# A change to a kernel

A Trainium2 kernel in raw Bass. Each change is traced through the code before it is run; then its result is given, and at the end why.

## The inputs

The reference program's inputs, by name, type and shape:

~~~text
x: float32 [2, 1024, 256]
ctx_1024: float32 [2, 154, 256]
mask_SxS_bc0: bool [1024, 1024]
L0_xattn_Wq: float32 [256, 256]
L0_xattn_Wk: float32 [256, 256]
L0_xattn_Wv: float32 [256, 256]
L0_xattn_hist_W: float32 [256, 512]
L0_xattn_hist_b: float32 [512]
L0_xattn_hist_ln_g: float32 [512]
L0_xattn_hist_ln_b: float32 [512]
L0_xattn_ctx_W1: float32 [512, 128]
L0_xattn_ctx_b1: float32 [128]
L0_xattn_ctx_W2: float32 [128, 1]
L0_xattn_ctx_b2: float32 [1]
L0_xattn_kg_W1: float32 [512, 256]
L0_xattn_kg_b1: float32 [256]
L0_xattn_kg_ln_g: float32 [256]
L0_xattn_kg_ln_b: float32 [256]
L0_xattn_kg_W2: float32 [256, 144]
L0_xattn_kg_b2: float32 [144]
L0_xattn_proj_W: float32 [256, 256]
L0_xattn_proj_b: float32 [256]
L0_ffn_norm_w: float32 [256]
L0_ffn_w_macro: float32 [4, 256]
L0_ffn_w_micro: float32 [4, 2, 256]
L0_ffn_w1: float32 [8, 512, 256]
L0_ffn_w2: float32 [8, 256, 512]
~~~

## The kernel

This version passes the check below. Parts that the changes do not touch are left out, as marked.

~~~python
from contextlib import ExitStack
import concourse.bass as bass
from concourse import mybir
ALU = mybir.AluOpType
ACT = mybir.ActivationFunctionType
F32 = mybir.dt.float32
F32R = mybir.dt.float32r
BF16 = mybir.dt.bfloat16
X = mybir.AxisListType.X
P = 128
B, T, D = 2, 1024, 256
H, HD = 16, 16
DC = D // P
NT = B * T // P
TB = T // P
LPAD, RPAD = 3, 1
W = LPAD + T + RPAD
TAPS = 9
S2, CW = 77, 512
NCT = 4
UH = 8
NU = 2 * B
GH = 4
NG = NU * UH // GH
QB = 512
NQB = T // QB
VW = HD + 1
KROWS = 3 * HD
MROW = 2 * KROWS
BIG = 1.0e30
E, F, GROUPS = 8, 512, 4
FC = F // P
NB = B * T // QB
LOOPS = 2
LN_EPS, RMS_EPS, TOP_EPS = 1e-5, 1e-6, 1e-9
VEC = {}
_at = 0
for _name, _n in (("proj_b", D), ("norm_w", D), ("hist_b", CW), ("hist_g", CW), ("hist_beta", CW),
                  ("ctx_b1", CW // 4), ("ctx_W2", CW // 4), ("ctx_b2", 1), ("kg_b1", D), ("kg_g", D),
                  ("kg_beta", D), ("kg_b2", H * TAPS)):
    VEC[_name] = (_at, _at + _n)
    _at += _n
NVEC = _at
NKEEP = VEC["norm_w"][1]
class Steps:
    def __init__(self, engine, sem):
        self.engine, self.sem, self.n = engine, sem, 0
    def mark(self, ins):
        ins.then_inc(self.sem, 1)
        self.n += 1
        return self.n
    def link(self, ins):
        self.mark(ins)
        self.engine.wait_ge(self.sem, self.n)
def qblock_items():
    return [(qb, kt) for qb in range(NQB) for kt in range((qb + 1) * QB // P)]
ITEMS = qblock_items()
NI = len(ITEMS)
CHUNKS = [(h, qt, c) for h in range(GH) for qt in range(TB) for c in range((qt * P) // QB + 1)]
def chunk_column(qt, c):
    return qt if c == 0 else TB + qt - QB // P
def build(nc, x, ctxT, hist_W, ctx_W1, kg_W1, kg_W2, Wq, Wk, Wv, proj_W, vecs, wrT, w1T, w2T, mask, out,
          debug=None):
    kern_d = nc.dram_tensor("kern_scratch", (B, H * TAPS), F32, kind="Internal").ap()
    qs_d = nc.dram_tensor("q_parts_scratch", (2, NU, P, 3, T), F32, kind="Internal").ap()
    ks_d = nc.dram_tensor("k_parts_scratch", (2, NU, P, W), F32, kind="Internal").ap()
    ao_d = nc.dram_tensor("attn_scratch", (B * T, D), F32, kind="Internal").ap()
    qk_d = nc.dram_tensor("general_qk_scratch", (2, NU * P, W), F32, kind="Internal").ap()
    v_d = nc.dram_tensor("general_v_scratch", (B * H, P, TB, HD), F32, kind="Internal").ap()
    oh_d = nc.dram_tensor("general_out_scratch", (B * H, P, TB, HD), F32, kind="Internal").ap()
    x1_d = nc.dram_tensor("residual_scratch", (B * T, D), F32, kind="Internal").ap()
    with ExitStack() as whole:
        def sem(name):
            return whole.enter_context(nc.semaphore(name))
        def keep(name, shape, dt=F32):
            return whole.enter_context(nc.sbuf_tensor(name, shape, dt))
        ident = keep("ident", [P, P])
        vkeep = keep("vkeep", [P, NKEEP])
        ones = keep("ones", [P, 1])
        const_ready = sem("const_ready")
        vkeep_in = sem("vkeep_in")
        with ExitStack() as two:
            def sb2(name, shape, dt=F32):
                return two.enter_context(nc.sbuf_tensor(name, shape, dt))
            qT = sb2("qT", [P, NU, W])
            kT = sb2("kT", [P, NU, W])
            vaug = sb2("vaug", [P, NT * H * VW + 32])
            vaug_t = vaug[:, 0:NT * H * VW].rearrange("p (t h e) -> p t h e", t=NT, h=H)
            mask_flag = sb2("mask_flag", [1, 1], mybir.dt.int32)
            kerP = sb2("kerP", [P, NU, TAPS])
            block1(nc, sem, ident, ones, vkeep, const_ready, vkeep_in, qT, kT, vaug, vaug_t, kerP,
                   kern_d, x, ctxT, hist_W, ctx_W1, kg_W1, kg_W2, Wq, Wk, Wv, vecs, mask, mask_flag)
            if debug and debug("b1", locals()):
                return
            other_mask = nc.values_load(mask_flag[0:1, 0:1], min_val=0, max_val=P)
            with nc.If(other_mask > 0):
                general_attention(nc, sem, ident, qT, kT, vaug_t, mask, kern_d, qk_d, v_d, oh_d, ao_d)
            with nc.Else():
                block2(nc, sem, ident, qT, kT, vaug, vaug_t, kerP, qs_d, ks_d, ao_d)
        if debug and debug("b2", locals()):
            return
        block3(nc, sem, ident, vkeep, x, ao_d, x1_d, proj_W, wrT, w1T, w2T, out)
def block1(nc, sem, ident, ones, vkeep, const_ready, vkeep_in, qT, kT, vaug, vaug_t, kerP,
           kern_d, x, ctxT, hist_W, ctx_W1, kg_W1, kg_W2, Wq, Wk, Wv, vecs, mask, mask_flag):
    with ExitStack() as ctx:
        def sb(name, shape, dt=F32):
            return ctx.enter_context(nc.sbuf_tensor(name, shape, dt))
# ... lines 108 to 139 left out
        banks = [ctx.enter_context(nc.psum_tensor(f"work{i}", [P, 512], F32)) for i in range(4)]
        cbank = [ctx.enter_context(nc.psum_tensor(f"ctxb{i}", [P, 512], F32)) for i in range(4)]
# ... lines 142 to 151 left out
        ring = [("xT", c, n) for n in range(4) for c in range(DC)]
        ring += [("qk", which, u, blk) for u in range(NU) for which in range(2) for blk in range(2)]
        ring += [("v", t) for t in range(NT)]
        before = [0, 12, 16, 20, 24, 28, 32, 36]
        block = ctx.enter_context(nc.Block())
        def vec(name, rows):
            a, b = VEC[name]
            return vrow[0:rows, a:b]
        @block.sync
        def _(sp):
# ... lines 162 to 174 left out
            sp.wait_ge(kern_out, 16)
            for u in range(NU):
                b, half = divmod(u, 2)
                row = kern_d[b:b + 1, half * UH * TAPS:(half + 1) * UH * TAPS]
                src = bass.AP(row.tensor, row.offset, [[TAPS, UH], [0, HD], [1, TAPS]])
                sp.dma_start(kerP[:, u, :], src).then_inc(kern_in, 16)
            sp.wait_ge(kern_in, 16 * NU)
        @block.gpsimd
        def _(pool):
# ... lines 184 to 197 left out
        def _(pe):
            pe.wait_ge(const_ready, 2)
            done = [0]
            def take():
# ... lines 202 to 213 left out
                elif item[0] == "qk":
                    _, which, u, blk = item
                    b, half = divmod(u, 2)
                    if i == 8:
                        pe.wait_ge(qkv_in, 48)
                        pe.wait_ge(work_free, 8)
                    t0 = b * T + blk * QB
                    for c in range(DC):
                        last = nc.tensor.matmul(bank[:], (wq, wk)[which][:, c, half * P:(half + 1) * P],
                                                xnT[:, c, t0:t0 + QB], start=(c == 0), stop=(c == DC - 1))
                else:
                    t = item[1]
                    for c in range(DC):
# ... lines 227 to 229 left out
            def ring_to(n):
                while done[0] < n:
                    take()
# ... lines 233 to 264 left out
            for t in range(NCT):
                b, part = divmod(t, 2)
                last = nc.tensor.matmul(cbank[2][0:S2, t:t + 1], awr[0:1, b, part * S2:(part + 1) * S2],
                                        ones[0:1, 0:1], start=True, stop=True)
            last.then_inc(ctx_pe, 1)
            pe.wait_ge(ctx_dve, 8)
            for c in range(CW // P):
                for t in range(NCT):
                    b, part = divmod(t, 2)
                    last = nc.tensor.matmul(cbank[3][:, c * B + b:c * B + b + 1], eh[:, t, c * P:(c + 1) * P],
                                            awc[:, t:t + 1], start=(part == 0), stop=(part == 1))
# ... lines 276 to 293 left out
            last.then_inc(ctx_pe, 1)
            ring_to(len(ring))
        @block.scalar
        def _(act):
            done = [0]
            def take():
# ... lines 300 to 306 left out
                elif item[0] == "qk":
# ... lines 308 to 310 left out
                    dst = (qT, kT)[which][:, u, LPAD + blk * QB:LPAD + (blk + 1) * QB]
                    ins = nc.scalar.mul(dst, bank[:], HD ** -0.5 if which == 0 else 1.0)
                else:
                    t = item[1]
                    ins = nc.scalar.copy(vaug_t[:, t, :, 0:HD], bank[:, 0:D].rearrange("p (h d) -> p h d", d=HD))
                ins.then_inc(work_free, 1)
            def ring_to(n):
                while done[0] < n:
                    take()
# ... lines 320 to 344 left out
            nc.scalar.activation(kp[:], kp[:], ACT.Exp).then_inc(ctx_act, 1)
            ring_to(len(ring))
        @block.vector
        def _(dve):
            s = Steps(dve, dve_steps)
            def compare_mask(a, b_):
                for t in range(a, b_):
                    if t == 0:
                        dve.wait_ge(mask_in, 16)
                        dve.wait_ge(causal_ready, 1)
                    s.link(nc.vector.tensor_tensor(differs[:], mask_words[:, t, :].bitcast(mybir.dt.uint8), causal[:, T - t * P:2 * T - t * P],
                                                   ALU.not_equal))
                    s.link(nc.vector.tensor_reduce(diff_max[:, t:t + 1], differs[:], X, ALU.max))
            for t in range(NT):
                if t % 4 == 0:
# ... lines 360 to 389 left out
            for t in range(NCT):
                last = nc.vector.tensor_tensor(eh[:, t, :], eh[:, t, :], vec("hist_beta", S2), ALU.add)
                s.mark(last) if t < NCT - 1 else last.then_inc(ctx_dve, 1)
            compare_mask(0, 4)
            dve.wait_ge(ctx_pe, 2)
            for t in range(NCT):
                last = nc.vector.tensor_copy(ehT[:, t, :, :].rearrange("p c s -> p (c s)"), cbank[t][:, 0:CW // P * S2])
                s.mark(last) if t < NCT - 1 else last.then_inc(ctx_dve, 1)
            dve.wait_ge(ctx_pe, 3)
            b1 = vec("ctx_b1", S2).unsqueeze(1).to_broadcast([S2, NCT, CW // 4])
            nc.vector.tensor_tensor(ag[:], cbank[0][0:S2, :].rearrange("p (t n) -> p t n", t=NCT), b1,
                                    ALU.add).then_inc(ctx_dve, 1)
            compare_mask(4, TB)
            nc.vector.tensor_reduce(diff_max[:, TB:TB + 1], diff_max[:, 0:TB], X, ALU.max).then_inc(diff_ready, 1)
            dve.wait_ge(ctx_act, 3)
            w2 = vec("ctx_W2", S2).unsqueeze(1).to_broadcast([S2, NCT, CW // 4])
# ... lines 406 to 408 left out
            dve.wait_ge(ctx_pe, 4)
            scores = cbank[1][0:1, 0:NCT * S2].rearrange("p (b s) -> p b s", b=B)
            s.link(nc.vector.tensor_reduce(aws[:, 0:B], scores, X, ALU.max))
            nc.vector.tensor_tensor(awr[:], scores, aws[:, 0:B].unsqueeze(2).to_broadcast([1, B, 2 * S2]),
                                    ALU.subtract).then_inc(ctx_dve, 1)
            dve.wait_ge(flag_ready, 1)
# ... lines 415 to 436 left out
            s.link(nc.vector.tensor_tensor(kpf, cbank[2][0:B, 0:H * TAPS], vec("kg_b2", B), ALU.add))
            s.link(nc.vector.tensor_reduce(ks[:, 0:H], kp[:], X, ALU.max))
            nc.vector.tensor_tensor(kp[:], kp[:], ks[:, 0:H].unsqueeze(2).to_broadcast([B, H, TAPS]),
                                    ALU.subtract).then_inc(ctx_dve, 1)
# ... lines 441 to 447 left out
def newton(nc, s, r, v):
    with ExitStack() as c:
        t = c.enter_context(nc.sbuf_tensor(f"newton{s.n}", [r.shape[0], r.shape[1]], F32))
        s.link(nc.vector.tensor_tensor(t[:], r, r, ALU.mult))
        s.link(nc.vector.tensor_tensor(t[:], t[:], v, ALU.mult))
        s.link(nc.vector.tensor_scalar(t[:], t[:], -0.5, 1.5, ALU.mult, ALU.add))
        s.link(nc.vector.tensor_tensor(r, r, t[:], ALU.mult))
def block2(nc, sem, ident, qT, kT, vaug, vaug_t, kerP, qs_d, ks_d, ao_d):
    with ExitStack() as ctx:
        def sb(name, shape, dt=F32):
            return ctx.enter_context(nc.sbuf_tensor(name, shape, dt))
# ... lines 459 to 463 left out
        K = sb("K", [MROW + 1, 2 * GH, T], F32R)
# ... lines 465 to 485 left out
        spair = [ctx.enter_context(nc.psum_tensor(f"spair{i}", [P, 2, QB], F32)) for i in range(2)]
        ringb = [ctx.enter_context(nc.psum_tensor(f"ring{i}", [P, QB], F32)) for i in range(2)]
        pv = [ctx.enter_context(nc.psum_tensor(f"pv{i}", [P, QB], F32)) for i in range(NQB)]
# ... lines 489 to 504 left out
        def ucol(t, u, t0, shift):
            return t[:, u, LPAD + t0 + shift:LPAD + t0 + shift + QB]
        def stage_ring(g):
            out = []
            nxt = g + 1
            if nxt < NG:
                if nxt % 2 == 0:
                    out.append((0, ("diag", nxt // 2)))
                first = 1 if g >= 0 else 0
                per = -(-len(CHUNKS) // (NI - 2)) if g >= 0 else len(CHUNKS)
                for n, c in enumerate(CHUNKS):
                    out.append((min(first + n // per, NI - 1) if g >= 0 else 0, ("max", nxt, c)))
                out.append((NI, ("turn_m", nxt)))
            if g >= 0:
# ... lines 519 to 523 left out
        rings[NG] = [(0, ("out", NG - 1, 1))]
        def stage_items(g, slot):
            return [it for s_, it in rings[g] if s_ == slot]
        flat = [it for g in range(-1, NG + 1) for s_ in range(NI + 1) for it in stage_items(g, s_)]
        ring_index = {it: n for n, it in enumerate(flat)}
        block = ctx.enter_context(nc.Block())
        @block.sync
        def _(sp):
            def write_parts(u):
                for half in range(2):
                    n = 2 * u + half
                    t0 = half * QB
                    sp.wait_ge(qhi_ready, n + 1)
                    sp.dma_start(qs_d[0, u, :, :, t0:t0 + QB], qhi[:].bitcast(F32)).then_inc(qhi_out, 16)
                    sp.wait_ge(qlo_ready, n + 1)
                    sp.dma_start(qs_d[1, u, :, :, t0:t0 + QB], qlo[:].bitcast(F32)).then_inc(qlo_out, 16)
                    if half == 0:
                        sp.wait_ge(khilo_ready, 2 * u + 2)
                        sp.dma_start(ks_d[0, u], khi[:].bitcast(F32)).then_inc(k_out, 16)
                        sp.dma_start(ks_d[1, u], klo[:].bitcast(F32)).then_inc(k_out, 16)
# ... lines 544 to 559 left out
            def load_q2(g, qb):
                u, h0 = g // 2, GH * (g % 2)
                if g >= 1:
                    sp.wait_ge(s_full, 2 * (NI * (g - 1) + (QB // P if qb == 0 else NI)))
                sp.wait_ge(qlo_out, 32 * (u + 1))
                for h in range(GH):
                    r = HD * (h0 + h)
                    for part in range(2):
                        sp.dma_start(Q2[part * KROWS:(part + 1) * KROWS, qb, h, :].bitcast(F32),
                                     qs_d[1, u, r:r + HD, :, qb * QB:(qb + 1) * QB]).then_inc(q2_in[qb], 16)
            def load_vprev(g):
                b, h0 = g // 4, GH * (g % 4)
                if g >= 1:
                    sp.wait_ge(own_ready, 3 * g)
                for k in range(TB):
                    sp.dma_start(vprev[1:P, k, :, :],
                                 vaug_t[0:P - 1, b * TB + k, h0:h0 + GH, 0:HD]).then_inc(vprev_in, 16)
                    sp.dma_start(vprev[0:1, k, :, :],
                                 vaug_t[P - 1:P, b * TB + max(k - 1, 0), h0:h0 + GH, 0:HD]).then_inc(vprev_in, 16)
            def place_max(g):
                sp.wait_ge(ring_free, ring_index[("turn_m", g)] + 1)
                s0 = GH * (g % 2)
                sp.dma_start(Q1[MROW:MROW + 1, s0:s0 + GH, :].bitcast(F32), mrow[:]).then_inc(mrow_in, 16)
            def write_ao(g, qb):
                n = 2 * g + qb
                sp.wait_ge(ao_ready, n + 1)
                b, h0 = g // 4, GH * (g % 4)
                r0 = b * T + qb * QB
                dst = ao_d[r0:r0 + QB, h0 * HD:(h0 + GH) * HD].rearrange("(k p) d -> p k d", p=P)
                sp.dma_start(dst, ao[:, n % 2, :, :, :].rearrange("p k h d -> p k (h d)")).then_inc(ao_out[n % 2], 16)
# ... lines 590 to 596 left out
            for g in range(NG):
                if g + 1 < NG and g >= 1:
                    load_kq1(g + 1)
                if g >= 1:
                    write_ao(g - 1, 1)
                if g + 1 < NG:
                    load_vprev(g + 1)
                if g % 2 == 0 and g // 2 + 1 < NU:
                    write_parts(g // 2 + 1)
                if g + 1 < NG:
# ... lines 607 to 615 left out
        def _(pool):
            s = Steps(pool, pool_steps)
            nc.gpsimd.tensor_copy(identb[:], ident[:]).then_inc(const2, 1)
            for m in (mask_q, mask_k, first_neg, sumsel):
                s.mark(nc.gpsimd.memset(m[:], 1.0 if m is sumsel else 0.0))
            pool.wait_ge(pool_steps, s.n)
            for h in range(0, 2 * GH, GH):
# ... lines 623 to 669 left out
            for g in range(NG):
                if g % 2 == 0 and g // 2 + 1 < NU:
                    prepare(g // 2 + 1)
                if g + 1 < NG:
                    own_terms(g + 1)
        @block.scalar
        def _(act):
            def round_q(n):
                act.wait_ge(taps_done, n + 1)
                if n:
                    act.wait_ge(qhi_out, 16 * n)
                nc.scalar.copy(qhi[:], qf[:]).then_inc(qhi_ready, 1)
            def exps(g, i, pair):
                n = g * NI + i
                qb, kt = ITEMS[i]
                off = max(0, kt * P - qb * QB)
                act.wait_ge(s_full, 2 * n + pair + 1)
                if n >= 2:
                    act.wait_ge(pv_done, n - 1)
                nc.scalar.activation(Pt[:, n % 2, 2 * pair:2 * pair + 2, off:QB], spair[pair][:, :, off:QB],
                                     ACT.Exp).then_inc(p_ready, 1)
            def turn_out(g, qb):
                act.wait_ge(pv_done, g * NI + (QB // P if qb == 0 else NI))
                if g >= 1:
                    act.wait_ge(ring_full, ring_index[("out", g - 1, qb)] + 1)
                nc.scalar.copy(oT[:, qb, :], pv[qb][:]).then_inc(o_ready, 1)
            def own_exps(g):
                act.wait_ge(dless_ready, g + 1)
                nc.scalar.activation(e01[:, g % 2], e01[:, g % 2], ACT.Exp).then_inc(e01_ready, 1)
            round_q(0)
            round_q(1)
            own_exps(0)
            for g in range(NG):
                for i in range(NI):
                    for pair in range(2):
                        exps(g, i, pair)
                    if i == 1 and g >= 1:
                        turn_out(g - 1, 1)
                    if i == 5:
                        turn_out(g, 0)
                    if g % 2 == 0 and g // 2 + 1 < NU and i in (2, 6):
                        round_q(2 * (g // 2 + 1) + (0 if i == 2 else 1))
                if g + 1 < NG:
                    own_exps(g + 1)
            turn_out(NG - 1, 1)
        @block.tensor
        def _(pe):
            pe.wait_ge(const2, 5)
            def ring_take(it):
                n = ring_index[it]
                bank = ringb[n % 2]
                if n >= 2:
                    pe.wait_ge(ring_free, n - 1)
                if it[0] == "diag":
                    u = it[1]
                    pe.wait_ge(dprod_ready, 4 * (u + 1))
                    for kind in range(2):
                        for k in range(TB):
                            col = (kind * TB + k) * UH
                            last = nc.tensor.matmul(bank[:, col:col + UH], dprod[:, kind, k * P:(k + 1) * P],
                                                    sumsel[:], start=True, stop=True)
                elif it[0] == "max":
                    _, g, (h, qt, c) = it
                    slot = GH * (g % 2) + h
                    if (qt, c) == (0, 0):
                        pe.wait_ge(kq1_in[slot], 64 * (g // 2 + 1))
                    lo, hi = c * QB, min((c + 1) * QB, (qt + 1) * P)
                    ma, mb = max(qt * P - 2, lo), hi
                    masked = mb > ma
                    last = nc.tensor.matmul(bank[:, 0:hi - lo], Q1[0:MROW, slot, qt * P:(qt + 1) * P],
                                            K[0:MROW, slot, lo:hi], start=True, stop=not masked)
                    if masked:
                        o = ma - (qt * P - 2)
                        last = nc.tensor.matmul(bank[:, ma - lo:mb - lo], identb[:], mask_q[:, o:o + mb - ma],
                                                start=False, stop=True)
                elif it[0] == "turn_m":
                    g = it[1]
                    pe.wait_ge(nm_ready, g + 1)
                    last = nc.tensor.transpose(bank[0:GH * TB, 0:P], nm[:].rearrange("p h t -> p (h t)"), ident[:])
                else:
                    _, g, qb = it
                    pe.wait_ge(o_ready, 2 * g + qb + 1)
                    for k in range(4):
                        last = nc.tensor.transpose(bank[:, k * P:(k + 1) * P], oT[:, qb, k * P:(k + 1) * P], ident[:])
                last.then_inc(ring_full, 1)
            def scores(g, i, pair):
                n = g * NI + i
                qb, kt = ITEMS[i]
                q0, q1 = max(kt * P, qb * QB), (qb + 1) * QB
                if n >= 1:
                    pe.wait_ge(p_ready, 2 * (n - 1) + pair + 1)
                if i == 0:
                    pe.wait_ge(mrow_in, 16 * (g + 1))
                if kt == 0:
                    pe.wait_ge(q2_in[qb], 128 * (g + 1))
                ma, mb = max(kt * P, q0), min(kt * P + P + 2, q1)
                masked = mb > ma
                for j in range(2):
                    h = 2 * pair + j
                    slot = GH * (g % 2) + h
                    bank = spair[pair][:, j, :]
                    o = q0 - qb * QB
                    keys = slice(kt * P, (kt + 1) * P)
                    nc.tensor.matmul(bank[:, o:QB], K[:, slot, keys], Q1[:, slot, q0:q1], start=True, stop=False)
                    last = nc.tensor.matmul(bank[:, o:QB], K[0:MROW, slot, keys], Q2[:, qb, h, o:QB],
                                            start=False, stop=not masked)
                    if masked:
                        a, b_ = ma - qb * QB, mb - qb * QB
                        last = nc.tensor.matmul(bank[:, a:b_], identb[:], mask_k[:, ma - kt * P:mb - kt * P],
                                                start=False, stop=True)
                last.then_inc(s_full, 1)
            def weigh(g, i):
                n = g * NI + i
                qb, kt = ITEMS[i]
                off = max(0, kt * P - qb * QB)
                pe.wait_ge(p_ready, 2 * (n + 1))
                if kt == 0 and g >= 1:
                    pe.wait_ge(o_ready, 2 * (g - 1) + qb + 1)
                t = (g // 4) * TB + kt
                for h in range(GH):
                    c0 = (t * H + GH * (g % 4) + h) * VW
                    last = nc.tensor.matmul(pv[qb][32 * h:32 * h + 32, off:QB], vaug[:, c0:c0 + 32],
                                            Pt[:, n % 2, h, off:QB], start=(kt == 0),
                                            stop=(kt == (qb + 1) * QB // P - 1))
                last.then_inc(pv_done, 1)
            for s_ in range(NI + 1):
                for it in stage_items(-1, s_):
                    ring_take(it)
            for g in range(NG):
                for i in range(NI):
                    scores(g, i, 0)
                    scores(g, i, 1)
                    if i:
                        weigh(g, i - 1)
                    for it in stage_items(g, i):
                        ring_take(it)
                weigh(g, NI - 1)
                for it in stage_items(g, NI):
                    ring_take(it)
            for it in stage_items(NG, 0):
                ring_take(it)
        @block.vector
        def _(dve):
            s = Steps(dve, dve_steps)
            def taps(n, steps):
                u, half = divmod(n, 2)
                t0 = half * QB
                if n and 0 in steps:
                    dve.wait_ge(qhi_ready, n)
                    dve.wait_ge(dprod_ready, 2 * n)
                    dve.wait_ge(qlo_ready, n)
                q = [ucol(qT, u, t0, i - 1) for i in range(3)]
                k = [[kerP[:, u, 3 * i + j:3 * i + j + 1] for j in range(3)] for i in range(3)]
                mid = {0: (qf[:, 0, :], qf[:, 0, :]), 1: (q1a[:], q1a[:]), 2: (q2a[:], q2b[:])}
                for step in steps:
                    i, j = 2 - step // 3, step % 3
                    if i == 2:
                        s.mark(nc.vector.tensor_scalar(mid[j][0], q[2], k[2][j], None, ALU.mult))
                    else:
                        src = mid[j][0] if i == 1 else mid[j][1]
                        dst = mid[j][1] if i == 1 else qf[:, j, :]
                        if j == 0:
                            dve.wait_ge(dve_steps, s.n)
                        ins = nc.vector.scalar_tensor_tensor(dst, q[i], k[i][j], src, ALU.mult, ALU.add)
                        if (i, j) == (0, 2):
                            ins.then_inc(taps_done, 1)
                        else:
                            s.mark(ins)
            def low_parts(n):
                dve.wait_ge(qhi_ready, n + 1)
                if n:
                    dve.wait_ge(qlo_out, 16 * n)
                nc.vector.tensor_tensor(qlo[:], qf[:], qhi[:].bitcast(F32), ALU.subtract).then_inc(qlo_ready, 1)
            def ring_give(it):
                n = ring_index[it]
                bank = ringb[n % 2]
                dve.wait_ge(ring_full, n + 1)
                if it[0] == "diag":
                    ins = nc.vector.tensor_copy(d01[:].rearrange("p c t h -> p (c t h)"), bank[:, 0:2 * TB * UH])
                    ins.then_inc(ring_free, 1)
                    dve.wait_ge(ring_free, n + 1)
                    s.mark(nc.vector.tensor_scalar(d01[:, 1, 0, :], d01[:, 1, 0, :], first_neg[:, 0:1], None, ALU.add))
                elif it[0] == "max":
                    _, g, (h, qt, c) = it
                    width = min((c + 1) * QB, (qt + 1) * P) - c * QB
                    col = chunk_column(qt, c)
                    nc.vector.tensor_reduce(mx[:, h, col:col + 1], bank[:, 0:width], X, ALU.max).then_inc(ring_free, 1)
                elif it[0] == "turn_m":
                    g = it[1]
                    if g:
                        dve.wait_ge(mrow_in, 16 * g)
                    nc.vector.tensor_copy(mrow[:], bank[0:GH * TB, 0:P]).then_inc(ring_free, 1)
                else:
                    _, g, qb = it
                    w, rows = g % 2, slice(4 * qb, 4 * qb + 4)
                    o = bank[:].rearrange("p (k h e) -> p k h e", k=4, h=GH)
                    m = 2 * g + qb
                    dve.wait_ge(own_ready, 3 * (g + 1))
                    if m:
                        dve.wait_ge(ao_ready, m)
                    if m >= 2:
                        dve.wait_ge(ao_out[m % 2], 16 * (m // 2))
                    s.mark(nc.vector.tensor_tensor(rl[:], o[:, :, :, HD], esum[:, w, rows, :], ALU.add))
                    ins = nc.vector.tensor_tensor(num[:], o[:, :, :, 0:HD], own[:, w, rows, :, :], ALU.add)
                    ins.then_inc(ring_free, 1)
                    dve.wait_ge(ring_free, n + 1)
                    s.link(nc.vector.reciprocal(rl[:], rl[:]))
                    nc.vector.tensor_tensor(ao[:, m % 2], num[:], rl[:].unsqueeze(3).to_broadcast([P, 4, GH, HD]),
                                            ALU.mult).then_inc(ao_ready, 1)
            def finish_max(g):
                hh = GH * (g % 2)
                dv = [d01[:, k, :, hh:hh + GH] for k in range(2)]
                last = ring_index[("max", g, CHUNKS[-1])]
                dve.wait_ge(ring_free, last + 1)
                dve.wait_ge(dve_steps, s.n)
                hi = (T - QB) // P
                s.link(nc.vector.tensor_tensor(mx[:, :, TB - hi:TB], mx[:, :, TB - hi:TB], mx[:, :, TB:TB + hi], ALU.max))
                for k in range(2):
                    s.link(nc.vector.tensor_tensor(mx[:, :, 0:TB], mx[:, :, 0:TB],
                                                   dv[k].rearrange("p t h -> p h t"), ALU.max))
                if g:
                    dve.wait_ge(ring_full, ring_index[("turn_m", g - 1)] + 1)
                nc.vector.tensor_scalar(nm[:].bitcast(F32R), mx[:, :, 0:TB], -1.0, None, ALU.mult).then_inc(nm_ready, 1)
                dve.wait_ge(nm_ready, g + 1)
                if g >= 2:
                    dve.wait_ge(own_ready, 3 * (g - 1))
                for k in range(2):
                    ins = nc.vector.tensor_tensor(e01[:, g % 2, k], dv[k], nm[:].rearrange("p h t -> p t h"), ALU.add)
                    s.mark(ins) if k == 0 else ins.then_inc(dless_ready, 1)
            dve.wait_ge(const2, 5)
            for half in range(2):
                taps(half, range(9))
                low_parts(half)
            for it in stage_items(-1, 0):
                ring_give(it)
            finish_max(0)
            for it in stage_items(-1, NI):
                ring_give(it)
            for g in range(NG):
                more = g % 2 == 0 and g // 2 + 1 < NU
                n0 = 2 * (g // 2 + 1)
                for i in range(NI):
                    for it in stage_items(g, i):
                        ring_give(it)
                    if more:
                        if i < 2:
                            taps(n0, range(0, 5) if i == 0 else range(5, 9))
                        if i == 3:
                            low_parts(n0)
                        if i in (4, 5):
                            taps(n0 + 1, range(0, 5) if i == 4 else range(5, 9))
                        if i == 7:
                            low_parts(n0 + 1)
                if g + 1 < NG:
                    finish_max(g + 1)
                    for it in stage_items(g, NI):
                        ring_give(it)
            for it in stage_items(NG, 0):
                ring_give(it)
def general_attention(nc, sem, ident, qT, kT, vaug_t, mask, kern_d, qk_d, v_d, oh_d, ao_d):
    HEADS = B * H
    NP2 = NQB * TB
    with ExitStack() as ctx:
        def sb(name, shape, dt=F32):
            return ctx.enter_context(nc.sbuf_tensor(name, shape, dt))
        mask_words = sb("g_mask", [P, TB, T // 4], mybir.dt.int32)
        keep = sb("g_keep", [P, TB, T], BF16)
        drop = sb("g_drop", [P, TB, T], BF16)
        shift = sb("g_shift", [P, 3, P])
        corner = sb("g_corner", [P, 2, P])
        qh, kh = sb("g_q", [HD, T]), sb("g_k", [HD, T])
        vh = sb("g_v", [P, TB, HD])
        taps = sb("g_taps", [P, TAPS])
        band = sb("g_band", [P, 3, P])
        part = sb("g_part", [P, 3, P])
        edge = sb("g_edge", [P, 2, 3, P])
        s0 = sb("g_s0", [P, TB, T + 2])
        sc = sb("g_sc", [P, T])
        pr = sb("g_p", [P, T])
        prT = sb("g_pT", [P, TB, P])
        nmax, total = sb("g_nmax", [P, 1]), sb("g_total", [P, 1])
        oh = sb("g_oh", [P, TB, HD])
        spare = sb("g_spare", [P, 1])
        sbank, cbank, tbank = ([ctx.enter_context(nc.psum_tensor(f"g_{n}bank{i}", [P, QB], F32)) for i in range(2)]
                               for n in ("s", "c", "t"))
        obank = ctx.enter_context(nc.psum_tensor("g_o", [P, QB], F32))
        mask_in, dumped, head_in, head_out = (sem(n) for n in ("g_mask_in", "g_dumped", "g_head_in", "g_head_out"))
        masks_ready, shifts_ready, steps, psteps = (sem(n) for n in ("g_masks", "g_shifts", "g_steps", "g_psteps"))
        bands_ready, s_full, s_free, c_full, c_free = (sem(n) for n in (
            "g_bands", "g_s_full", "g_s_free", "g_c_full", "g_c_free"))
        max_ready, p_ready, t_full, t_free, o_full, o_free = (sem(n) for n in (
            "g_max", "g_p_ready", "g_t_full", "g_t_free", "g_o_full", "g_o_free"))
# ... lines 962 to 964 left out
        def _(sp):
# ... lines 966 to 974 left out
            with sp.Fori(0, HEADS) as i:
# ... lines 976 to 980 left out
                row = kern_d.rearrange("b (h t) -> (b h) t", t=TAPS)[bass.ds(i, 1), :]
                sp.dma_start(taps[:], row.partition_broadcast(P).rearrange("p o t -> p (o t)")).then_inc(head_in, 16)
                sp.wait_ge(o_free, i * TB + TB + 1)
                sp.dma_start(oh_d[bass.ds(i, 1)].rearrange("o p t d -> (o p) t d"), oh[:]).then_inc(head_out, 16)
# ... lines 985 to 991 left out
        def _(pool):
            s = Steps(pool, psteps)
            s.mark(nc.gpsimd.memset(shift[:], 0.0))
            s.link(nc.gpsimd.memset(corner[:], 0.0))
            for i in range(3):
                s.link(nc.gpsimd.affine_select(out=shift[:, i, :], in_=shift[:, i, :], compare_op=ALU.not_equal,
                                               fill=1.0, base=1 - i, pattern=[[-1, P]], channel_multiplier=1))
            for n, base in enumerate((1 - P, P - 1)):
                s.link(nc.gpsimd.affine_select(out=corner[:, n, :], in_=corner[:, n, :], compare_op=ALU.not_equal,
                                               fill=1.0, base=base, pattern=[[-1, P]], channel_multiplier=1))
            nc.gpsimd.memset(spare[:], 0.0).then_inc(shifts_ready, 1)
        @block.tensor
        def _(pe):
            with pe.Fori(0, HEADS) as i:
                pe.wait_ge(head_in, i * 64 + 64)
                for n in range(NP2):
                    qt, c = divmod(n, NQB)
                    pe.wait_ge(s_free, i * NP2 + n + 1)
                    nc.tensor.matmul(sbank[n % 2][:], qh[:, qt * P:(qt + 1) * P], kh[:, c * QB:(c + 1) * QB],
# ... lines 1011 to 1013 left out
                for qt in range(TB):
                    for c in range(NQB):
# ... lines 1016 to 1019 left out
                        for m, (w, t, j) in enumerate(taken):
                            last = nc.tensor.matmul(cbank[n % 2][:], w[:, j, :], s0[:, t, c * QB + j:c * QB + j + QB],
                                                    start=(m == 0), stop=(m == len(taken) - 1))
                        last.then_inc(c_full, 1)
                    pe.wait_ge(p_ready, i * TB + qt + 1)
# ... lines 1025 to 1036 left out
        def _(act):
            act.sem_inc(t_free, 2)
            with act.Fori(0, HEADS) as i:
                for qt in range(TB):
                    act.wait_ge(max_ready, i * TB + qt + 1)
                    nc.scalar.activation(pr[:], sc[:], ACT.Exp, bias=nmax[:, 0:1], accum_out=total[:]).then_inc(p_ready, 1)
                    for c in range(NQB):
                        act.wait_ge(t_full, i * NP2 + NQB * qt + c + 1)
                        nc.scalar.copy(prT[:, 4 * c:4 * c + 4, :].rearrange("p k q -> p (k q)"), tbank[c][:]).then_inc(t_free, 1)
        @block.vector
        def _(dve):
# ... lines 1048 to 1056 left out
            NS = 6
            with dve.Fori(0, HEADS) as i:
                dve.wait_ge(head_in, i * 64 + 64)
                tap = [taps[:, 3 * r:3 * r + 3].unsqueeze(2).to_broadcast([P, 3, P]) for r in range(3)]
                wide = lambda a: a.unsqueeze(1).to_broadcast([P, 3, P])
                nc.vector.tensor_tensor(band[:], wide(shift[:, 0, :]), tap[0], ALU.mult).then_inc(steps, 1)
# ... lines 1063 to 1071 left out
                for n in range(NP2):
                    qt, c = divmod(n, NQB)
                    dve.wait_ge(s_full, i * NP2 + n + 1)
                    nc.vector.tensor_tensor(s0[:, qt, 1 + c * QB:1 + (c + 1) * QB], sbank[n % 2][:],
                                            keep[:, qt, c * QB:(c + 1) * QB], ALU.mult).then_inc(s_free, 1)
                for qt in range(TB):
# ... lines 1078 to 1083 left out
                    dve.wait_ge(c_free, i * NP2 + NQB * (qt + 1) + 2)
                    nc.vector.tensor_reduce(nmax[:], sc[:], X, ALU.max, negate=True).then_inc(max_ready, 1)
                    dve.wait_ge(p_ready, i * TB + qt + 1)
                    dve.wait_ge(o_full, i * TB + qt + 1)
# ... lines 1088 to 1092 left out
def block3(nc, sem, ident, vkeep, x, ao_d, x1_d, proj_W, wrT, w1T, w2T, out):
    KS = E * FC
    NR = LOOPS * NB
    BT = QB // P
    NE12 = GROUPS + E
    LR = 32 + NE12
    CR = 32 + E
    HB, SB = 3, 5
    with ExitStack() as ctx:
        def sb(name, shape, dt=F32):
            return ctx.enter_context(nc.sbuf_tensor(name, shape, dt))
# ... lines 1104 to 1131 left out
        hb = [ctx.enter_context(nc.psum_tensor(f"hb{i}", [P, QB], F32)) for i in range(HB)]
        cb = ctx.enter_context(nc.psum_tensor("cb", [P, QB], F32))
        acc = [ctx.enter_context(nc.psum_tensor(f"acc{i}", [P, QB], F32)) for i in range(DC)]
        misc = [ctx.enter_context(nc.psum_tensor(f"misc{i}", [P, QB], F32)) for i in range(2)]
# ... lines 1136 to 1151 left out
        def items_at(r, k):
            out_ = []
            if k == 1 and r + 1 < NB:
                out_ += [("aoT", r + 1, c) for c in range(DC)]
            if k == 2 and r + 1 < NB:
                out_ += [("proj", r + 1, half) for half in range(2)]
            if k == 6 and r >= 1:
                out_ += [("z", r - 1, half) for half in range(2)]
            if r + 1 < NR:
                out_ += {11: [("x", r + 1, c) for c in range(DC)], 14: [("logits", r + 1)],
                         16: [("turn_l", r + 1)], 27: [("turn_c", r + 1)]}.get(k, [])
            return out_
# ... lines 1164 to 1166 left out
        def piece_of(w, e, c):
            if w == 1:
                return (lambda t: t[:, c, e, :]), (lambda st: st)
            return (lambda t: t[:, 2 * c:2 * c + 2, e, :]), (lambda st: st.rearrange("p (a d) -> p a d", a=2))
# ... lines 1171 to 1180 left out
            def write_x1(n):
                sp.wait_ge(x1_ready, n + 1)
                sp.dma_start(x1_d[n * QB:(n + 1) * QB, :].rearrange("(t p) d -> p t d", p=P),
                             z[:, BT * n:BT * n + BT, :]).then_inc(x1_out, 16)
            def write_out(n):
                sp.wait_ge(out_ready, n + 1)
                sp.dma_start(out[n * QB:(n + 1) * QB, :].rearrange("(t p) d -> p t d", p=P),
                             z[:, BT * n:BT * n + BT, :]).then_inc(out_done, 16)
# ... lines 1189 to 1205 left out
        def _(pool):
# ... lines 1207 to 1217 left out
            for i, (w, e, c) in enumerate(pieces):
# ... lines 1219 to 1225 left out
                nc.gpsimd.tensor_tensor(to(lo), view(stage[:, i % 2, :]), to(hi).bitcast(F32),
                                        ALU.subtract).then_inc(wlo_done, 1)
                if i + 2 < len(pieces):
                    pool.wait_ge(wlo_done, i + 1)
                    load_piece(nc, pool, stage, w1T, w2T, pieces, i + 2, stage_in)
        @block.tensor
        def _(pe):
            def take(it):
# ... lines 1234 to 1243 left out
                elif kind == "proj":
                    _, n, half = it
                    pe.wait_ge(misc_free, index[("aoT", n, DC - 1)] + 1)
                    if n == 0 and half == 0:
                        pe.wait_ge(proj_in, 16)
                    for j in range(2):
# ... lines 1250 to 1274 left out
                elif kind == "turn_l":
                    r = it[1]
                    pe.wait_ge(misc_free, index[("logits", r)] + 1)
                    for t in range(BT):
                        last = nc.tensor.transpose(bank[:, t * LR:(t + 1) * LR], both[0:LR, 0, t * P:(t + 1) * P],
                                                   ident[0:LR, 0:LR])
                else:
                    r = it[1]
                    pe.wait_ge(c_ready, r + 1)
# ... lines 1284 to 1286 left out
            def spread(g):
                e = g % E
                if g:
                    pe.wait_ge(hc_done, FC * g)
                if e == 0:
                    pe.wait_ge(misc_free, index[("turn_c", g // E)] + 1)
                nc.tensor.matmul(cb[:], esel[:, e:e + 1].to_broadcast([CR, P]), cs[:],
                                 start=True, stop=True).then_inc(cb_full, 1)
            def hidden(kk):
                r, k = divmod(kk, KS)
                e, f = divmod(k, FC)
                if kk >= HB:
                    pe.wait_ge(silu_done, kk - HB + 1)
                if r == 0 and f == 0:
                    pe.wait_ge(wlo_done, 4 * e + 2)
                if k == 0:
# ... lines 1303 to 1310 left out
            def outward(kk):
                r, k = divmod(kk, KS)
                e, f = divmod(k, FC)
                pe.wait_ge(lo_done, kk + 1)
                if r == 0 and f == 0:
                    pe.wait_ge(wlo_done, 4 * e + 4)
                if k == 0 and r:
                    pe.wait_ge(yT_ready, r)
                for c in range(DC):
                    for n, (a, part) in enumerate(((0, hh), (0, hl), (1, hh))):
                        last = nc.tensor.matmul(acc[c][:], w2[a][:, f, e, c * P:(c + 1) * P], part[:, kk % SB, :],
                                                start=(k == 0 and n == 0), stop=(k == KS - 1 and n == 2))
                last.then_inc(l2_done, 1)
            pe.wait_ge(consts, 1)
# ... lines 1325 to 1327 left out
            for kk in range(NR * KS + FC):
                r, k = divmod(kk, KS)
                if k % FC == 2 and kk < NR * KS:
                    spread(kk // FC)
                for it in items_at(r, k):
# ... lines 1333 to 1340 left out
        def _(act):
            def weight_hi(i):
                w, e, c = pieces[i]
                to, view = piece_of(w, e, c)
                act.wait_ge(stage_in[i % 2], 16 * (i // 2 + 1))
                nc.scalar.copy(to((w1, w2)[w - 1][0]), view(stage[:, i % 2, :])).then_inc(whi_done, 1)
            def steps_at(r, k):
                n = r + 1
                if k == 4 and n < NB:
                    act.wait_ge(ln_var, n + 1)
                    nc.scalar.activation(sd[:, 0, :], sd[:, 0, :], ACT.Sqrt).then_inc(ln_std, 1)
                if k == 4 and r >= 1:
                    act.wait_ge(l2_done, KS * r)
                    if n < NB:
# ... lines 1355 to 1375 left out
            def silu(kk):
                act.wait_ge(h_full, kk + 1)
                if kk >= HB:
                    act.wait_ge(lo_done, kk - HB + 1)
                nc.scalar.activation(hs[:, kk % HB, :], hb[kk % HB][:], ACT.Silu).then_inc(silu_done, 1)
            def high(kk):
                act.wait_ge(hc_done, kk + 1)
                if kk >= SB:
                    act.wait_ge(l2_done, kk - SB + 1)
                nc.scalar.copy(hh[:, kk % SB, :], hs[:, kk % HB, :]).then_inc(hi_done, 1)
# ... lines 1386 to 1389 left out
            for kk in range(NR * KS + 1):
                r, k = divmod(kk, KS)
                if r == 0 and k % FC == 0 and 4 * (kk // FC + 1) < len(pieces):
                    for i in range(4 * (kk // FC + 1), 4 * (kk // FC + 1) + 4):
                        weight_hi(i)
# ... lines 1395 to 1401 left out
        def _(dve):
# ... lines 1403 to 1406 left out
            def root(which, ready, eps_in):
                v = mv[:, :, 1]
                s.link(eng.tensor_scalar(v, v, *eps_in, ALU.mult, ALU.add))
                eng.tensor_copy(sd[:, which, :], v).then_inc(ready, 1)
            def root_end(which, done, count):
                dve.wait_ge(done, count)
                r_ = sd[:, which, :]
                s.link(eng.reciprocal(r_, r_))
                t = mm[:, :, 0]
                s.link(eng.tensor_tensor(t, r_, r_, ALU.mult))
                s.link(eng.tensor_tensor(t, t, mv[:, :, 1], ALU.mult))
                s.link(eng.tensor_scalar(t, t, -0.5, 1.5, ALU.mult, ALU.add))
                s.link(eng.tensor_tensor(r_, r_, t, ALU.mult))
            def give(it):
# ... lines 1421 to 1427 left out
                elif kind == "proj":
# ... lines 1429 to 1431 left out
                    for j in range(2):
                        t = BT * n + 2 * half + j
                        o = eng.tensor_tensor(z[:, t, :], z[:, t, :], bank[:, j * D:(j + 1) * D], ALU.add)
                        s.mark(o) if j == 0 else o.then_inc(misc_free, 1)
                    dve.wait_ge(misc_free, i + 1)
                    for j in range(2):
                        t = BT * n + 2 * half + j
                        o = eng.tensor_tensor(z[:, t, :], z[:, t, :], proj_b, ALU.add)
                        s.mark(o) if half == 0 or j == 0 else o.then_inc(x1_ready, 1)
                elif kind == "z":
                    _, r, half = it
                    n = r % NB
                    zt = z[:, BT * n + 2 * half:BT * n + 2 * half + 2, :].rearrange("p t d -> p (t d)")
                    eng.tensor_tensor(zt, zt, bank[:], ALU.add).then_inc(misc_free, 1)
                    if half == 1 and r >= NB:
                        dve.wait_ge(rows_in, 16 * (NB + n + 1))
                        dve.wait_ge(misc_free, i + 1)
# ... lines 1449 to 1458 left out
                elif kind == "turn_l":
# ... lines 1460 to 1463 left out
                    pairs = lg[:, :, GROUPS:NE12].rearrange("p t (g m) -> p t g m", m=2)
                    s.link(eng.tensor_reduce(mm[:, :, 0:1], lg[:, :, 0:GROUPS], X, ALU.max))
                    s.link(eng.tensor_reduce(mm[:, :, 1:1 + GROUPS], pairs, X, ALU.max))
                    s.mark(eng.tensor_tensor(lg[:, :, 0:GROUPS], lg[:, :, 0:GROUPS],
                                             mm[:, :, 0:1].to_broadcast([P, BT, GROUPS]), ALU.subtract))
                    eng.tensor_tensor(pairs, pairs, mm[:, :, 1:1 + GROUPS].unsqueeze(3).to_broadcast([P, BT, GROUPS, 2]),
                                      ALU.subtract).then_inc(misc_free, 1)
                else:
                    r = it[1]
                    dve.wait_ge(chi_done, r + 1)
# ... lines 1474 to 1476 left out
            def combine(r):
                dve.wait_ge(logits_exp, r + 1)
                G = GROUPS
# ... lines 1480 to 1509 left out
            def steps_at(r, k):
# ... lines 1511 to 1541 left out
                if k == 10:
                    root_end(1, rms_std, n + 1)
                    for t in range(BT):
                        o = eng.scalar_tensor_tensor(xn[:, t, :], z[:, BT * blk + t, :], sd[:, 1, t:t + 1], norm_w,
                                                     ALU.mult, ALU.mult)
                        s.mark(o) if t < BT - 1 else o.then_inc(xn_ready, 1)
                if k == 13:
                    for c in range(DC):
# ... lines 1550 to 1558 left out
            def combined(kk):
                dve.wait_ge(silu_done, kk + 1)
                dve.wait_ge(cb_full, kk // FC + 1)
                h = hs[:, kk % HB, :]
                eng.tensor_tensor(h, h, cb[:], ALU.mult).then_inc(hc_done, 1)
            def low(kk):
                dve.wait_ge(hi_done, kk + 1)
                eng.tensor_tensor(hl[:, kk % SB, :], hs[:, kk % HB, :], hh[:, kk % SB, :].bitcast(F32),
                                  ALU.subtract).then_inc(lo_done, 1)
# ... lines 1568 to 1584 left out
def load_piece(nc, engine, stage, w1T, w2T, pieces, i, stage_in):
    w, e, c = pieces[i]
    if w == 1:
        src = w1T[c * P:(c + 1) * P, e, :]
        dst = stage[:, i % 2, :]
    else:
        src = w2T[2 * c * P:(2 * c + 2) * P, e, :].rearrange("(a p) d -> p a d", p=P)
        dst = stage[:, i % 2, :].rearrange("p (a d) -> p a d", a=2)
    engine.dma_start(dst, src).then_inc(stage_in[i % 2], 16)
def kernel(**inputs):
# ... lines 1595 to 1600 left out
    args = {name: nc.dram_tensor(f"in_{name}", a.shape, _mybir.dt.from_np(a.dtype), kind="ExternalInput").ap()
            for name, a in arrays.items()}
    out = nc.dram_tensor("out_x", (B * T, D), F32, kind="ExternalOutput").ap()
# ... lines 1604 to 1628 left out
~~~

## The check

Each version is built for the chip and then run in the instruction-level simulator with its race detector on. The run must end, and the outputs must be finite and agree with the reference within bounds. A version can fail by a data race, a semaphore race, a deadlock, NaN or inf, wrong values, a read of memory that it has not written, or a refusal by the build. The simulator fills memory that was never written with NaN and refuses most reads of bytes that still belong to an earlier tile.

## Change 1, to the kernel above

~~~diff
--- before.py
+++ after.py
@@ -56,6 +56,7 @@
     return [(qb, kt) for qb in range(NQB) for kt in range((qb + 1) * QB // P)]
 ITEMS = qblock_items()
 NI = len(ITEMS)
+HALF_SLOTS = 5
 CHUNKS = [(h, qt, c) for h in range(GH) for qt in range(TB) for c in range((qt * P) // QB + 1)]
 def chunk_column(qt, c):
     return qt if c == 0 else TB + qt - QB // P
@@ -707,8 +708,8 @@
                         turn_out(g - 1, 1)
                     if i == 5:
                         turn_out(g, 0)
-                    if g % 2 == 0 and g // 2 + 1 < NU and i in (2, 6):
-                        round_q(2 * (g // 2 + 1) + (0 if i == 2 else 1))
+                    if g % 2 == 0 and g // 2 + 1 < NU and i in (HALF_SLOTS - 2, 2 * HALF_SLOTS - 2):
+                        round_q(2 * (g // 2 + 1) + i // HALF_SLOTS)
                 if g + 1 < NG:
                     own_exps(g + 1)
             turn_out(NG - 1, 1)
@@ -752,7 +753,7 @@
                     for k in range(4):
                         last = nc.tensor.transpose(bank[:, k * P:(k + 1) * P], oT[:, qb, k * P:(k + 1) * P], ident[:])
                 last.then_inc(ring_full, 1)
-            def scores(g, i, pair):
+            def scores(g, i, pair, ring_between):
                 n = g * NI + i
                 qb, kt = ITEMS[i]
                 q0, q1 = max(kt * P, qb * QB), (qb + 1) * QB
@@ -766,6 +767,8 @@
                 masked = mb > ma
                 for j in range(2):
                     h = 2 * pair + j
+                    if j:
+                        ring_between(2 * pair)
                     slot = GH * (g % 2) + h
                     bank = spair[pair][:, j, :]
                     o = q0 - qb * QB
@@ -797,11 +800,16 @@
                     ring_take(it)
             for g in range(NG):
                 for i in range(NI):
-                    scores(g, i, 0)
-                    scores(g, i, 1)
+                    items = stage_items(g, i)
+                    def ring_between(m):
+                        for it in items[m:m + 1]:
+                            ring_take(it)
+                    for pair in range(2):
+                        scores(g, i, pair, ring_between)
+                        ring_between(2 * pair + 1)
                     if i:
                         weigh(g, i - 1)
-                    for it in stage_items(g, i):
+                    for it in items[4:]:
                         ring_take(it)
                 weigh(g, NI - 1)
                 for it in stage_items(g, NI):
@@ -909,17 +917,15 @@
                 more = g % 2 == 0 and g // 2 + 1 < NU
                 n0 = 2 * (g // 2 + 1)
                 for i in range(NI):
-                    for it in stage_items(g, i):
-                        ring_give(it)
-                    if more:
-                        if i < 2:
-                            taps(n0, range(0, 5) if i == 0 else range(5, 9))
-                        if i == 3:
-                            low_parts(n0)
-                        if i in (4, 5):
-                            taps(n0 + 1, range(0, 5) if i == 4 else range(5, 9))
-                        if i == 7:
-                            low_parts(n0 + 1)
+                    items = stage_items(g, i)
+                    half, third = divmod(i, HALF_SLOTS)
+                    for m in range(max(len(items), 3)):
+                        for it in items[m:m + 1]:
+                            ring_give(it)
+                        if more and half < 2 and third < 3 and m < 3:
+                            taps(n0 + half, [3 * third + m])
+                    if more and half < 2 and third == HALF_SLOTS - 1:
+                        low_parts(n0 + half)
                 if g + 1 < NG:
                     finish_max(g + 1)
                     for it in stage_items(g, NI):
~~~

### Trace

1. Hunks in order.
 - `HALF_SLOTS = 5` is a new module constant.
 - ACT: `round_q` moves from slots i = 2 and 6 to `(HALF_SLOTS - 2, 2 * HALF_SLOTS - 2)`. It touches `qhi`, `qf`, `taps_done`, `qhi_out`, `qhi_ready`.
 - PE `scores`: a new callback, run before head j = 1 of each pair. It touches `ringb`, `ring_free`, `ring_full`.
 - PE loop: ring items 0..2 of a slot go between the score heads, item 3 after the last head, `items[4:]` after `weigh`.
 - DVE loop: ring gives alternate with single tap steps, and `low_parts` moves. It touches `qf`, `q1a`, `q2a`, `q2b`, `qlo`, `dve_steps`, `taps_done`.

2. Constants. qb 0 has 4 key tiles and qb 1 has 8, so NI = 12. CHUNKS has 4 × (4 + 8) = 48 entries and `per` = ceil(48/10) = 5. The "max" items fill slots 1..9 with five each and slot 10 with three. "diag" sits in slot 0 only when nxt is even, so g is odd. `turn_m` sits in slot 12, whose code is unchanged.

3. Is every ring item taken once, in `ring_index` order? Pair 0 calls `ring_between(0)` before j = 1, then `ring_between(1)`; pair 1 calls 2 and 3; `items[4:]` takes the rest. `items[m:m + 1]` is empty for a short list. The closure reads the `items` of the same trip. On DVE `range(max(len(items), 3))` covers all indices in the same order. The `n % 2` bank choice and the counts `ring_free >= n - 1` and `ring_full >= n + 1` stay valid.

4. Can a ring matmul break a score accumulation? Head j = 0 ends with `stop=not masked` or the mask matmul's `stop=True` before the callback runs. Head j = 1 opens with `start=True` in its own bank, `spair[pair][:, 1, :]`: [P, 2, 512] fp32 is two 2 KiB banks. Ring items write `ringb`, other banks. The Trainium skill's PSUM page says a first matmul clears bits over its own bank only, so neither group disturbs the other. ACT reads `spair` only after `s_full`, still incremented by the last matmul of j = 1. Matmuls complete in program order by the TensorE page, so that increment covers j = 0 as well.

5. Tap schedule. `divmod(i, 5)`: i = 0, 1, 2 give half 0, thirds 0, 1, 2, with steps 0-2, 3-5, 6-8; i = 5, 6, 7 do the same for half 1. i = 4 and 9 run `low_parts(n0)` and `low_parts(n0 + 1)`. i = 10, 11 have half 2 and are excluded. Slot 0 of an even g may hold no item, yet three trips still run. All nine steps occur once per half.

6. Are tap dependencies kept when each call holds one step? `if n and 0 in steps` fires only for `[0]`, the first call, before `qf` is overwritten; it waits on `qhi_ready`, `dprod_ready` and `qlo_ready`. Step 3 (j = 0) waits `dve.wait_ge(dve_steps, s.n)`, covering marks of steps 0-2, so steps 4 and 5 may read `q1a` and `q2a`. Step 6 likewise covers 3-5 before steps 7 and 8 read `q1a` and `q2b`. `s` is shared across calls, and marks from an intervening "out" give only raise a count that DVE itself meets. The page on VectorE warns that a same-engine read after a write needs a semaphore; these waits supply it.

7. Do ring gives touch tap buffers? "max" writes `mx`, "out" writes `rl`, `num` and `ao`, "turn_m" writes `mrow`, "diag" writes `d01`. None is `qf`, `q1a`, `q2a` or `q2b`. The access shapes are unchanged, so operand legality is too.

8. `round_q` numbering: i = 3 gives 3 // 5 = 0 and i = 8 gives 1, so n0 and n0 + 1 in order. At i = 3 ACT waits for `taps_done` n0 + 1, set by step 8 in DVE slot 2. `low_parts(n0)` at the end of DVE slot 4 waits for that `qhi_ready`. At i = 8 the taps ended in slot 7, and `low_parts(n0 + 1)` is in slot 9.
 `qhi` overwrite: `round_q(n0 + 1)` waits `qhi_out >= 16(n0 + 1)` for the DMA read. Its `taps_done` comes after step 0 of the second half, which waited `qlo_ready >= n0 + 1`, hence after the DVE read of `qhi`.

9. Cycle through DVE, ACT and PE? Before the end of slot 4 DVE's tap waits concern earlier parts only. PE in slot 3 needs at most the item two before each one, all given ahead of that `low_parts`, so scores(g, 3) finish, ACT runs exps(g, 3) and `round_q(n0)`, and DVE resumes. PE may meanwhile stop mid-scores of slot 5 on `ring_free`; ACT needs only slot 3 and earlier. The second half repeats this with slots 8, 9 and 10. At slot 5 the wait for `dprod_ready` needs the pool's product after `taps_done` of slot 2; `prepare` is partly left out, but its input now comes before the same wait.

10. SP: `write_parts` needs `qhi_ready`, then `qlo_ready`, half 0 first, which matches slots 3, 4, 8, 9. `qhi_out` for half 1 needs only half 0's DMA, issued before the SP waits for `qlo_ready`. Before `write_parts` stand `load_kq1`, `write_ao(g - 1, 1)` and `load_vprev`; the middle one needs the "out" of g - 1. The last part lands after slot 9, still before `place_max(g + 1)` can follow slot 12.

11. Could an "out" item stop PE inside scores whose exps it needs? `turn_out(g - 1, 1)` runs after exps(g, 1), and `turn_out(g, 0)` after exps(g, 5). In slot 2 or later, and 6 or later, PE needs only finished slots: exps at n = 12g + 1 ask `pv_done >= 12g`, and at 12g + 5 ask 12g + 4, met by weigh(g, 3) at PE's i = 4. `turn_out(g, 0)` asks 12g + 4 as well. Slots 1 or 5 with an early list index would be a cycle: ACT would want `s_full` of pair 0 while PE waits for `o_ready`. The lines of `stage_ring` that place "out" are left out, so the slots cannot be fixed. Nothing printed puts them at 1 or 5.

12. "max" in slot 1 waits for `kq1_in` earlier than before, within scores(g, 1). `load_kq1(g + 1)` heads SP's pass g; its waits are left out, but the printed SP calls before it belong to earlier passes, and the scores of those passes' groups are complete.

13. Weighing. The printed orders, counts and banks close. The riskiest new access is the ring matmul between two score heads, closed by the separate `ringb` banks and `pe.wait_ge(ring_free, n - 1)`. The remaining risk is a deadlock should a hidden "out" slot coincide with its `turn_out`. The forecast is that the check is passed.

Verdict before the run: it passes the check (chance of passing: 84 in 100).

### Result

The version passed the check.

## Why change 1 passed

A near version deadlocked:

~~~text
DeadlockException: Deadlock detected!
simulate(): machine quiescent with 57 timeline(s) still parked — deadlock:
  core 0 I-1727: parked on SemWait { wait: SyncWait { sync_type: semaphore, id: 153, ant_name: Some("qlo_ready"), wait_mode: sem_ge_imm, wait_value: Some(3), wait_reg: None }, receive_overhead_ns: 0 }
  core 0 I-2265: parked on SemWait { wait: SyncWait { sync_type: semaphore, id: 151, ant_name: Some("taps_done"), wait_mode: sem_ge_imm, wait_value: Some(4), wait_reg: None }, receive_overhead_ns: 35 }
[cut]
~~~

From that version to this one:

~~~diff
--- before.py
+++ after.py
@@ -57,4 +57,5 @@
 ITEMS = qblock_items()
 NI = len(ITEMS)
+HALF_SLOTS = 5
 CHUNKS = [(h, qt, c) for h in range(GH) for qt in range(TB) for c in range((qt * P) // QB + 1)]
 def chunk_column(qt, c):
@@ -708,6 +709,6 @@
                     if i == 5:
                         turn_out(g, 0)
-                    if g % 2 == 0 and g // 2 + 1 < NU and i in (3, 7):
-                        round_q(2 * (g // 2 + 1) + (0 if i == 3 else 1))
+                    if g % 2 == 0 and g // 2 + 1 < NU and i in (HALF_SLOTS - 2, 2 * HALF_SLOTS - 2):
+                        round_q(2 * (g // 2 + 1) + i // HALF_SLOTS)
                 if g + 1 < NG:
                     own_exps(g + 1)
@@ -918,5 +919,5 @@
                 for i in range(NI):
                     items = stage_items(g, i)
-                    half, third = divmod(i, 4)
+                    half, third = divmod(i, HALF_SLOTS)
                     for m in range(max(len(items), 3)):
                         for it in items[m:m + 1]:
@@ -924,6 +925,6 @@
                         if more and half < 2 and third < 3 and m < 3:
                             taps(n0 + half, [3 * third + m])
-                    if more and i in (4, 8):
-                        low_parts(n0 + i // 4 - 1)
+                    if more and half < 2 and third == HALF_SLOTS - 1:
+                        low_parts(n0 + half)
                 if g + 1 < NG:
                     finish_max(g + 1)
~~~

The easiest place to break is the start of the second q half on the vector queue. `taps(n0 + 1, [0])` waits `dve.wait_ge(qlo_ready, n)` with n = n0 + 1, and only `low_parts(n0)`, later or earlier on that same queue, raises `qlo_ready` to n0 + 1. The rule, from the code, is that a queue cannot wait for an increment that stands behind the wait on itself.

Here `half, third = divmod(i, HALF_SLOTS)` starts half 1 at i = 5, while `third == HALF_SLOTS - 1` runs `low_parts(n0)` at the end of i = 4. The kernel before the change had the same order: `low_parts` at i == 3, second half at 4.

The near version used `divmod(i, 4)`, so half 1 began at i = 4, and `low_parts` came after slot 4's steps (`i in (4, 8)`). With g = 0, n0 = 2: step 0 of part 3 waits for `qlo_ready` 3, which `low_parts(2)` alone gives. I-1727 is parked on exactly that value. I-2265, on `taps_done` 4, waits for step 8 of part 3, which the parked vector queue never issues. The message does not name its queue; by the printed order `round_q(3)`, at i = 7, is not reached, because PE stops in slot 4 on `ring_free` and ACT then waits for `s_full` of slot 5. Each 5-slot half now has its own place for `low_parts`.

On a chip. No chip run of this version is shown, and a pass in the simulator leaves that open.

The trace in hindsight. The forecast was right. Steps 5, 6 and 9 decided it: half 1 starts in slot 5, its step 0 waits on `qlo_ready`, and `low_parts(n0)` ends slot 4. Step 9 covers this ("Before the end of slot 4 DVE's tap waits concern earlier parts only") without naming the `qlo_ready` wait of slot 5 as the tight one. The counts recompute: 12 items, 48 chunks, `per` 5, `pv_done` 12g and 12g + 4.

Steps 9, 11 and 12 rested partly on left-out lines (`prepare`, the "out" slots in `stage_ring`, `load_kq1`); the result settles those doubts for this program in the simulator, as no deadlock occurred.

To carry over. When a loop is re-cut into halves whose first step waits for the previous half's last instruction on the same in-order queue, compute the slot and position of both for each half and check that the increment is issued before the wait.
